# A change to a kernel

A Trainium2 kernel in Tile for eight cores. Each change is traced through the code before it is run; then its result is given, and at the end why.

## The inputs

From the reference program:

~~~python
kernel_name = 'mk_xattn_ffn_d2_seqx_r4_cc5652'
~~~

The reference program's inputs, by name, type and shape, before any split over the cores:

~~~text
x: bfloat16 [8, 512, 256]
ctx_1024: bfloat16 [8, 64, 256]
mask_Bx1x1xS2_ff0: bfloat16 [8, 1, 1, 64]
L0_xattn_wq: bfloat16 [256, 256]
L0_xattn_bq: bfloat16 [256]
L0_xattn_wk: bfloat16 [256, 256]
L0_xattn_bk: bfloat16 [256]
L0_xattn_wv: bfloat16 [256, 256]
L0_xattn_bv: bfloat16 [256]
L0_xattn_wo: bfloat16 [256, 256]
L0_xattn_bo: bfloat16 [256]
L0_ffn_w_router: bfloat16 [256]
L0_ffn_w_block: bfloat16 [256, 256]
L1_xattn_Wq: bfloat16 [256, 256]
L1_xattn_bq: bfloat16 [256]
L1_xattn_Wk: bfloat16 [256, 256]
L1_xattn_bk: bfloat16 [256]
L1_xattn_Wv: bfloat16 [256, 256]
L1_xattn_bv: bfloat16 [256]
L1_xattn_Wo: bfloat16 [256, 256]
L1_xattn_bo: bfloat16 [256]
L1_ffn_gate_w: bfloat16 [8, 256]
L1_ffn_gate_up_proj: bfloat16 [8, 2048, 256]
L1_ffn_down_proj: bfloat16 [8, 256, 1024]
~~~

## The kernel

This version passes the check below. Parts that the changes do not touch are left out, as marked.

~~~python
import contextlib
import numpy as np
import ml_dtypes
import concourse.bass as bass
from concourse import mybir
from concourse.dve_ops import TENSOR_TENSOR_REDUCE
from concourse.libnrt import CoreAddress, logical_to_physical_core_id
from concourse.replica_groups import get_dma_mask_from_physical
A = mybir.AluOpType
F = mybir.ActivationFunctionType
AX = mybir.AxisListType
f32 = mybir.dt.float32
f16 = mybir.dt.float16
# ... lines 14 to 36 left out
def kernel(tc, ins, outs):
# ... lines 38 to 42 left out
    with tc.tile_pool(name="wp", bufs=1) as wp, tc.tile_pool(name="sp", bufs=1) as sp, \
            tc.tile_pool(name="tp", bufs=2) as tp, contextlib.ExitStack() as front:
# ... lines 45 to 52 left out
        class InOrder:
            def __init__(self, eng):
                self.eng = eng
            def __getattr__(self, name):
                f = getattr(self.eng, name)
                return lambda *a, **k: seq(f(*a, **k))
        V, S, T, G = InOrder(nc.vector), InOrder(nc.scalar), InOrder(nc.tensor), InOrder(nc.gpsimd)
        def psS(dt=f32, n=1024):
            return ps.tile([128, n], dt, name="psS", tag="S", bufs=2)
        def psA(dt=f32, n=512):
            return ps.tile([128, n], dt, name="psA", tag="a", bufs=3)
        def psW(dt=f32, n=512):
            return ps.tile([128, n], dt, name="psW", tag="w", bufs=1)
        S.preload_act_table_set("natural_log_exp_and_others")
        xb = sp.tile([128, 4, 256], bf16, name="xb", tag="xh", bufs=3)
# ... lines 68 to 76 left out
        slots = {"L0_xattn_wk": (0, 0), "L0_xattn_wq": (0, 1), "L0_xattn_wv": (0, 2), "L0_xattn_wo": (0, 3), "L0_ffn_w_block": (1, 4),
                 "L1_xattn_Wk": (1, 0), "L1_xattn_Wq": (1, 1), "L1_xattn_Wv": (1, 2), "L1_xattn_Wo": (1, 3)}
        def load_w(name, eng):
            a, b = slots[name]
            t = wraw[a][:, b]
            eng.dma_start(out=t, in_=ins[name].rearrange("(a p) d -> p a d", p=128))
            return t
        def load_col(name, eng):
            t = wp.tile([128, 2], bf16, name="c_" + name)
            eng.dma_start(out=t[:], in_=ins[name].rearrange("(a p) -> p a", p=128))
            return t
        def load_row(name, eng):
            t = wp.tile([128, 256], bf16, name="r_" + name)
            eng.dma_start(out=t[:], in_=ins[name][:].unsqueeze(0).to_broadcast([128, 256]))
            return t
        wk0 = load_w("L0_xattn_wk", nc.scalar)
        wq0 = load_w("L0_xattn_wq", nc.scalar)
# ... lines 94 to 101 left out
        gur = sp.tile([128, 16, 256], bf16, name="gur", tag="pT", bufs=2)
        nc.sync.dma_start(out=gur[:], in_=ins["L1_ffn_gate_up_proj"].rearrange("e (a p) d -> p (e a) d", p=128))
        xr = sp.tile([128, 4, 256], f32, name="xr0", tag="xf", bufs=5)
        x1 = sp.tile([128, 4, 256], f32, name="x1", tag="xf", bufs=5)
        dnr = sp.tile([128, 2, 1024], bf16, name="dnr", tag="xf", bufs=5)
        nc.sync.dma_start(out=dnr[:], in_=ins["L1_ffn_down_proj"].rearrange("e (a p) d -> p (e a) d", p=128))
        wr = load_row("L0_ffn_w_router", nc.sync)
        wk1 = load_w("L1_xattn_Wk", nc.sync)
        bk1 = load_col("L1_xattn_bk", nc.sync)
        mk = sp.tile([128, 64], bf16, name="mk")
        nc.sync.dma_start(out=mk[:], in_=ins["mask_Bx1x1xS2_ff0"].rearrange("b o q k -> (b o q) k").to_broadcast([128, 64]))
        wv1 = load_w("L1_xattn_Wv", nc.sync)
        wo1 = load_w("L1_xattn_Wo", nc.sync)
        bv1 = load_col("L1_xattn_bv", nc.sync)
        bo1 = load_row("L1_xattn_bo", nc.sync)
        gw = sp.tile([8, 256], bf16, name="gw")
        nc.sync.dma_start(out=gw[:], in_=ins["L1_ffn_gate_w"][:, :])
        wb = load_w("L0_ffn_w_block", nc.sync)
        wq1 = load_w("L1_xattn_Wq", nc.sync)
        bq1 = load_col("L1_xattn_bq", nc.sync)
        iota = sp.tile([128, 1024], f16, name="iota")
        nc.sync.dma_start(out=iota[:], in_=iot[:, :].to_broadcast([128, 1024]))
        identb = ck[:, 0:128]
# ... lines 125 to 127 left out
        ones = ck2[:, 1024:1152]
        tri = ck2[:, 1152:1280]
        eps = sp.tile([128, 1], f32, name="eps")
        V.memset(eps[:], 1e-5)
        msb = []
        for L in range(2):
            msb.append([])
            for h in range(2):
                t = sp.tile([128, 2, 128], bf16, name="ms%d%d" % (L, h))
                G.memset(t[:], 0.0)
                if L:
                    G.memset(t[:, :, 64:67], 1.0)
                msb[-1].append(t)
        ident16 = sp.tile([128, 128], f16, name="ident16")
        ident32 = sp.tile([128, 128], f32, name="ident32")
        m2f = sp.tile([128, 2], f32, name="m2f")
        G.tensor_copy(ident16[:], identb)
        G.tensor_copy(m2f[:], m2[:, 0:32:16])
        def cols_f32(b, name):
            t = sp.tile([128, 2], f32, name=name)
            G.tensor_copy(t[:], b[:])
            return t
        def evac(eng, dst, src):
            if eng is S:
                S.copy(dst, src)
            else:
                eng.tensor_copy(dst, src)
        def transpose_w(w, o, eng, pt):
            for k in range(2):
                for a in range(2):
                    T.transpose(pt[:, k * 256 + a * 128:k * 256 + (a + 1) * 128], w[:, a, k * 128:(k + 1) * 128], identb)
            evac(eng, o.rearrange("p a d -> p (a d)"), pt[:])
        def k_mm(wkT, pk):
            for hh in range(2):
                for k in range(2):
                    T.matmul(pk[:, hh * 64:hh * 64 + 64], lhsT=wkT[:, k, hh * 128:(hh + 1) * 128], rhs=cT[:, k, 0, :], start=(k == 0), stop=(k == 1))
        def spread(kbd, hh, kt, eng):
            eng.tensor_tensor(kbd[:, hh], kt[:].unsqueeze(1).to_broadcast([128, 8, 64]), kmask.unsqueeze(2).to_broadcast([128, 8, 64]), op=A.mult)
        def prep_v(L, wvT, pv):
            for k in range(2):
                T.matmul(pv[:, 0:256], lhsT=cT[:, k].rearrange("p r c -> p (r c)"), rhs=wvT[:, k, :], start=(k == 0), stop=(k == 1))
            vbd = wp.tile([128, 8, 34], f16, name="vbd%d" % L)
            G.tensor_copy(vbd[:, :, 32:34], m2[:, 0:32:16].unsqueeze(1).to_broadcast([128, 8, 2]))
            for i in range(2):
                S.activation(vbd[:, :, i * 16:(i + 1) * 16], pv[:, 0:256].rearrange("p (j c) -> p j c", j=8)[:, :, i * 16:(i + 1) * 16], F.Copy, scale=m2f[:, i:i + 1])
            return vbd
        def prep_b(L, woT, bv, bo, pb):
            for k in range(2):
                T.matmul(pb[:, 0:256], lhsT=bv[:, k:k + 1].to_broadcast([128, 128]), rhs=woT[:, k, :], start=(k == 0), stop=False)
            T.matmul(pb[:, 0:256], lhsT=identb, rhs=bo[:], start=False, stop=True)
            bc = wp.tile([128, 256], f32, name="bc%d" % L)
# ... lines 179 to 188 stand in the diff
        def nbias(mv, rs, nb, a, b):
            V.scalar_tensor_tensor(nb[:, a:b], mv[:, a:b, 0], -1.0, rs[:, a:b], A.mult, A.mult)
        def ln_tiles(name):
            return (sp.tile([128, 4, 2], f32, name="mv" + name), sp.tile([128, 4], f32, name="rs" + name),
                    sp.tile([128, 4], f32, name="nb" + name))
        def apply(o, x, rs, nb, j, eng):
            if eng is S:
                S.activation(o[:, j, :], x[:, j, :], F.Identity, bias=nb[:, j:j + 1], scale=rs[:, j:j + 1])
            else:
                eng.tensor_scalar(o[:, j, :], x[:, j, :], rs[:, j:j + 1], nb[:, j:j + 1], A.mult, A.add)
        def to_T(xn, o, h, eng):
            pt = psA(f16, 512)
            for k in range(2):
                for i in range(2):
# ... lines 203 to 214 stand in the diff
                T.matmul(sc[:, hh * 512:(hh + 1) * 512], lhsT=qT[:, hh, j * 128:(j + 1) * 128], rhs=kbd[:, hh].rearrange("p h k -> p (h k)"), start=True, stop=(mrow is None))
                if mrow is not None:
                    T.matmul(sc[:, hh * 512:(hh + 1) * 512], lhsT=ones, rhs=mrow, start=False, stop=True)
# ... lines 218 to 228 stand in the diff
                o = sT[:, i * 256:(i + 1) * 256]
                T.matmul(o, lhsT=kbd[:, hh, 2 * i:2 * i + 2, :].rearrange("p h k -> p (h k)"), rhs=qT[:, hh, h * 256:(h + 1) * 256], start=True, stop=False)
                T.matmul(o, lhsT=indL[:, hh * 4 + i, :], rhs=mT[:, h * 256:(h + 1) * 256], start=False, stop=True)
            S.activation(pT[:, hh * 4:hh * 4 + 4, :].rearrange("p a c -> p (a c)"), sT[:], F.Exp)
        def pv_mm(pT, vbd, i):
            pc = psA()
            for jp in range(8):
                T.matmul(pc[:, jp * 34:(jp + 1) * 34], lhsT=pT[:, jp, i * 128:(i + 1) * 128], rhs=vbd[:, jp, :], start=True, stop=True)
            return pc[:, 0:272].rearrange("p (j c) -> p j c", j=8)
        def normalise(pcs, cn, h):
            rds = []
            for i in range(2):
                rds.append(tp.tile([128, 8, 2], f32, name="rdn"))
                V.reciprocal(rds[i][:], pcs[i][:, :, 32:34])
            for i in range(2):
                V.tensor_tensor(cn[:, 2 * h + i, :].rearrange("p (j s c) -> p j s c", j=8, s=2), pcs[i][:, :, 0:32].rearrange("p j (s c) -> p j s c", s=2), rds[i][:].unsqueeze(3).to_broadcast([128, 8, 2, 16]), op=A.mult)
        def o_mm(cT_, woT, h):
            po = psA()
            for i in range(2):
                for hh in range(2):
                    T.matmul(po[:, i * 256:(i + 1) * 256], lhsT=cT_[:, hh, (2 * h + i) * 128:(2 * h + i + 1) * 128], rhs=woT[:, hh, :], start=(hh == 0), stop=(hh == 1))
            return po
        def residual(xo, xres, po, h):
            V.tensor_tensor(xo[:, 2 * h:2 * h + 2, :].rearrange("p a d -> p (a d)"), po[:], xres[:, 2 * h:2 * h + 2, :].rearrange("p a d -> p (a d)"), op=A.add)
        xn0 = sp.tile([128, 4, 256], f16, name="xn0", tag="xh", bufs=3)
        xT0 = sp.tile([128, 2, 512], f16, name="xT0", tag="xT", bufs=2)
        mv, rs, nb = ln_tiles("a0")
        stats(xb, 0, mv)
        rstd(mv, rs, 0, 2)
        stats(xb, 1, mv)
        rstd(mv, rs, 2, 4)
        pt = psA(bf16, 512)
        for k in range(2):
            T.transpose(pt[:, k * 128:k * 128 + 64], cx[:, k * 128:(k + 1) * 128], identb[0:64, 0:64])
        cT = sp.tile([128, 2, 2, 64], bf16, name="cT")
        nbias(mv, rs, nb, 0, 2)
        V.tensor_copy(cT[:], pt[:].rearrange("p (k c) -> p k c", k=4)[:, 0:2, 0:64].unsqueeze(2).to_broadcast([128, 2, 2, 64]))
        apply(xn0, xb, rs, nb, 0, V)
# ... lines 267 to 276 stand in the diff
        for hh in (1, 0):
# ... lines 278 to 284 stand in the diff
        qT0 = sp.tile([128, 2, 512], f16, name="qT0", tag="qT", bufs=1)
        q_half(wq0T, xT0, qT0, bqf0, 0)
        q_half(wq0T, xT0, qT0, bqf0, 1)
        sc = [scores(qT0, kbd0, None, 0), scores(qT0, kbd0, None, 1)]
        rowmax(msb[0][0][:, 0, 0:16], sc[0])
        rowmax(msb[0][0][:, 1, 0:16], sc[1])
        G.tensor_copy(ident32[:], identb)
        transpose_w(wv0, wv0T, S, psW(bf16, 512))
        transpose_w(wo0, wo0T, S, psW(bf16, 512))
# ... lines 294 to 300 stand in the diff
        bc0 = prep_b(0, wo0T, bv0, bo0, psA())
        for j in range(4):
            G.tensor_tensor(xr[:, j, :], xb[:, j, :], bc0[:], op=A.add)
        mine = sp.tile([128, 4096], bf16, name="mine", tag="pT", bufs=2)
# ... lines 305 to 438 stand in the diff
        mr = sp.tile([128, 64], f32, name="mr")
        G.tensor_copy(mh[:, 0, :], mf[:])
        G.tensor_tensor(mr[:], mf[:], mh[:, 0, :], op=A.subtract)
        G.tensor_copy(mh[:, 1, :], mr[:])
        G.tensor_tensor(mh[:, 2, :], mr[:], mh[:, 1, :], op=A.subtract)
        def mask_rows(r0, name):
            m = sp.tile([128, 64], bf16, name=name)
            t = sp.tile([128, 3, 64], bf16, name=name + "t")
            for r in range(3):
                G.tensor_tensor(t[:, r, :], mh[:, r, :], identb[:, r0 + r:r0 + r + 1].to_broadcast([128, 64]), op=A.mult)
            G.tensor_tensor(m[:], t[:, 0, :], t[:, 1, :], op=A.add)
            G.tensor_tensor(m[:], m[:], t[:, 2, :], op=A.add)
            return m
        mrow = mask_rows(0, "mrow0")
        mr512 = sp.tile([128, 8, 64], bf16, name="mr512")
        G.tensor_copy(mr512[:], mrow[:].unsqueeze(1).to_broadcast([128, 8, 64]))
        mrow2 = mask_rows(64, "mrow2")
# ... lines 456 to 467 stand in the diff
        wo1T = wraw[1][:, 5]
        def gate_prep():
            pg = psW()
            for k in range(2):
                T.transpose(pg[:, k * 8:k * 8 + 8], gwc[:, k * 128:(k + 1) * 128], ident32[0:8, 0:8])
            S.copy(gtmp[:, :, 0:8], pg[:, 0:16].rearrange("p (k c) -> p k c", k=2))
            G.tensor_copy(gwT[:, :, 0:8], gtmp[:, :, 0:8])
            G.tensor_tensor(gwT[:, :, 8:16], gtmp[:, :, 0:8], gwT[:, :, 0:8], op=A.subtract)
            transpose_w(wo1, wo1T, S, psW(bf16, 512))
            pg = psW()
            for f in range(2):
                for k in range(2):
                    T.matmul(pg[:, f * 16:(f + 1) * 16], lhsT=wo1T[:, k, f * 128:(f + 1) * 128], rhs=gwT[:, k, :], start=(k == 0), stop=(k == 1))
            gt2 = sp.tile([128, 2, 16], f32, name="gt2")
            S.copy(gt2[:], pg[:, 0:32].rearrange("p (k c) -> p k c", k=2))
            G.tensor_tensor(gt2[:, :, 0:8], gt2[:, :, 0:8], gt2[:, :, 8:16], op=A.add)
            G.tensor_copy(wgT[:, :, 0:8], gt2[:, :, 0:8])
            G.tensor_tensor(wgT[:, :, 8:16], gt2[:, :, 0:8], wgT[:, :, 0:8], op=A.subtract)
        with tc.collective(replica_groups=GROUPS, shared_outs=[every[:], everd[:]], sems=1) as cc:
            (recv,) = cc.sems
            inc = cc.remote_dma_broadcast_einops(every[:], mine[:], remote_sem=recv, repeat="R p f -> S p R f")
            inc += cc.remote_dma_broadcast_einops(everd[:], mind[:], remote_sem=recv, repeat="R p f -> S p R f")
            cc.wait_inc(recv, inc, acquire=[every[:], everd[:]])
        xr1 = sp.tile([128, 4, 256], f32, name="xr1", tag="xf", bufs=5)
        x3 = sp.tile([128, 4, 256], f32, name="x3", tag="xf", bufs=5)
        xn2 = sp.tile([128, 4, 256], f16, name="xn2", tag="xh", bufs=3)
        xT2 = sp.tile([128, 2, 512], f16, name="xT2", tag="xT", bufs=2)
        hl = sp.tile([128, 2, 4, 256], f16, name="hl", tag="pT", bufs=2)
        mrow = mr512[:].rearrange("p h k -> p (h k)")
        def split_residual(j):
            G.tensor_tensor(xr1[:, j, :], x2[:, j, :], bc1[:], op=A.add)
            G.tensor_copy(hl[:, 0, j, :], xr1[:, j, :])
            G.tensor_tensor(hl[:, 1, j, :], xr1[:, j, :], hl[:, 0, j, :], op=A.subtract)
        merge(1)
        rstd(mv2, rs2, 0, 2)
        nbias(mv2, rs2, nb2, 0, 2)
        apply(xn2, x2, rs2, nb2, 1, S)
        apply(xn2, x2, rs2, nb2, 0, V)
        stats(x2, 1, mv2)
        rstd(mv2, rs2, 2, 4)
        to_T(xn2, xT2, 0, S)
        nbias(mv2, rs2, nb2, 2, 4)
        apply(xn2, x2, rs2, nb2, 3, S)
        apply(xn2, x2, rs2, nb2, 2, V)
        qT1 = sp.tile([128, 2, 512], f16, name="qT1", tag="qT", bufs=1)
        q_half(wq1, xT2, qT1, bqf1, 0)
        sc = [scores(qT1, kbd1, mrow, 0)]
        to_T(xn2, xT2, 1, V)
        q_half(wq1, xT2, qT1, bqf1, 1)
        sc.append(scores(qT1, kbd1, mrow, 1))
        mx = [sp.tile([128, 2, 16], f32, name="mx%d" % h) for h in range(2)]
        r1 = [sp.tile([128, 2, 16], f32, name="r1%d" % h) for h in range(2)]
        def split_max(h):
            ms = msb[1][h]
            G.tensor_copy(ms[:, :, 0:16], mx[h][:])
            G.tensor_tensor(r1[h][:], mx[h][:], ms[:, :, 0:16], op=A.subtract)
            G.tensor_copy(ms[:, :, 16:32], r1[h][:])
            G.tensor_tensor(ms[:, :, 32:48], r1[h][:], ms[:, :, 16:32], op=A.subtract)
        split_residual(0)
        split_residual(1)
        rowmax(mx[0][:, 0, :], sc[0])
        rowmax(mx[0][:, 1, :], sc[1])
        gate_prep()
        split_max(0)
        split_residual(2)
        sc.append(scores(qT1, kbd1, mrow, 2))
# ... lines 534 to 547 stand in the diff
            for k in range(2):
                for i in range(2):
                    T.transpose(pt[:, k * 256 + i * 128:k * 256 + (i + 1) * 128], hl[:, part, 2 * h + i, k * 128:(k + 1) * 128], ident16[:])
            evac(eng, xhl[h][:, part].rearrange("p k c -> p (k c)"), pt[:])
        exps(kbd1, qT1, ind1, mT1, pT1[1], 1, 0)
        residual_T(0, 0, V)
        exps(kbd1, qT1, ind1, mT1, pT1[1], 1, 1)
        residual_T(0, 1, V)
        cn1 = sp.tile([128, 4, 256], f16, name="cn1", tag="xh", bufs=3)
        cTx1 = sp.tile([128, 2, 512], f16, name="cTx1", tag="cTx", bufs=1)
        lg = sp.tile([128, 4, 8], f32, name="lg")
        top = sp.tile([128, 4, 8], f32, name="top")
        def gate(h):
            pl = psW()
            for i in range(2):
                j = 2 * h + i
                mm = [(xhl[h][:, part, k, i * 128:(i + 1) * 128], gwT[:, k, :]) for part in range(2) for k in range(2)]
                mm += [(cTx1[:, hh, j * 128:(j + 1) * 128], wgT[:, hh, :]) for hh in range(2)]
                for n, (l, r) in enumerate(mm):
                    T.matmul(pl[:, i * 16:(i + 1) * 16], lhsT=l, rhs=r, start=(n == 0), stop=(n == len(mm) - 1))
            V.tensor_reduce(lg[:, 2 * h:2 * h + 2, :], pl[:, 0:32].rearrange("p (a s e) -> p a e s", a=2, s=2), axis=AX.X, op=A.add)
            for j in (2 * h, 2 * h + 1):
                V.max(top[:, j, :], lg[:, j, :])
        pcs = [pv_mm(pT1[0], vbd1, 0), pv_mm(pT1[0], vbd1, 1)]
        normalise(pcs, cn1, 0)
        residual_T(1, 0, V)
        to_T(cn1, cTx1, 0, V)
        pcs = [pv_mm(pT1[1], vbd1, 0), pv_mm(pT1[1], vbd1, 1)]
        po0 = o_mm(cTx1, wo1, 0)
        normalise(pcs, cn1, 1)
        residual_T(1, 1, S)
        to_T(cn1, cTx1, 1, S)
        residual(x3, xr1, po0, 0)
        gate(0)
        mv3, rs3, nb3 = ln_tiles("g")
        gate(1)
        sl = sp.tile([128, 4, 8], f32, name="sl")
        slb = sp.tile([128, 4, 8], bf16, name="slb")
        e1 = sp.tile([128, 4, 8], f32, name="e1")
        V.tensor_tensor(slb[:], lg[:], top[:, :, 1:2].to_broadcast([128, 4, 8]), op=A.is_ge)
        po1 = o_mm(cTx1, wo1, 1)
        pr = psA()
        for j in range(4):
            T.matmul(pr[:, 32:40], lhsT=ones, rhs=slb[:, j, :], start=(j == 0), stop=(j == 3))
        T.matmul(pr[:, 0:32], lhsT=tri, rhs=slb[:].rearrange("p j e -> p (j e)"), start=True, stop=False)
        for j in range(3):
            T.matmul(pr[:, 8 * (j + 1):32], lhsT=ones, rhs=slb[:, j:j + 1, :].to_broadcast([128, 3 - j, 8]), start=False, stop=(j == 2))
        V.tensor_tensor(sl[:], lg[:], top[:, :, 1:2].to_broadcast([128, 4, 8]), op=A.is_ge)
        stats(x3, 0, mv3)
        rstd(mv3, rs3, 0, 2)
        ni = sp.tile([1, 8], mybir.dt.int32, name="ni")
        V.tensor_scalar(ni[:], pr[0:1, 32:40], 1.0, None, A.max)
        rl = sp.tile([128, 4, 8], f32, name="rl")
        V.scalar_tensor_tensor(rl[:], pr[:, 0:32].rearrange("p (j e) -> p j e", j=4), 1.0, sl[:], A.add, A.mult)
        cn8 = sp.tile([128, 8], f32, name="cn8")
        residual(x3, xr1, po1, 1)
        nbias(mv3, rs3, nb3, 0, 2)
        stats(x3, 1, mv3)
        V.tensor_copy(cn8[:], pr[:, 32:40])
        xn3h = sp.tile([128, 4, 256], bf16, name="xn3h", tag="xh", bufs=3)
        apply(xn3h, x3, rs3, nb3, 0, S)
        apply(xn3h, x3, rs3, nb3, 1, S)
        rstd(mv3, rs3, 2, 4)
        S.preload_act_table_set("silu_and_others")
        dd = sp.tile([128, 4], f32, name="dd")
        V.tensor_tensor(dd[:], top[:, :, 1], top[:, :, 0], op=A.subtract)
        nbias(mv3, rs3, nb3, 2, 4)
        apply(xn3h, x3, rs3, nb3, 2, V)
        apply(xn3h, x3, rs3, nb3, 3, V)
        V.tensor_tensor(dd[:], dd[:], rs3[:], op=A.mult)
# ... lines 618 to 626 left out
        V, S, T, G = nc.vector, nc.scalar, nc.tensor, nc.gpsimd
# ... lines 628 to 631 left out
        xg = [sp.tile([128, 2, 512], bf16, name="xg%d" % i, tag=t, bufs=1) for i, t in enumerate(("qT", "cTx"))]
        sgt = [sp.tile([128, 2, 512], bf16, name="sg%d" % i, tag="xT", bufs=2) for i in range(2)]
# ... lines 634 to 642 left out
        def gather(e, eng):
            for k in range(2):
                px = psY()
                for j in range(4):
                    seq(T.matmul(px[:].shape_from_register(sT[e]), lhsT=xn3h[:, j, k * 128:(k + 1) * 128], rhs=P[e % 2][:, j, :].shape_from_register(sT[e]), start=(j == 0), stop=(j == 3)))
                o = xg[e % 2][:, k, :]
                if eng is S:
                    seq(S.activation(o.shape_from_register(s1[e]), px[:].shape_from_register(s1[e]), F.Copy))
                else:
                    seq(V.tensor_copy(o.shape_from_register(sV[e]), px[:].shape_from_register(sV[e])))
        def gate_up(e, it):
            sg = sgt[it // 2 % 2][:, it % 2, :]
            pg = ps2.tile([128, 2, 512], f32, name="psG", tag="gu", bufs=3)
            for half in range(2):
                for k in range(2):
                    c0 = k * 2048 + half * 1024 + it * 128
                    seq(T.matmul(pg[:, half, :].shape_from_register(sT[e]), lhsT=every[:, e, c0:c0 + 128], rhs=xg[e % 2][:, k, :].shape_from_register(sT[e]), start=(k == 0), stop=(k == 1)))
            seq(S.activation(sg.shape_from_register(s1[e]), pg[:, 0, :].shape_from_register(s1[e]), F.Silu))
            seq(V.custom_op(TENSOR_TENSOR_REDUCE, out=actt[e % 2][:, it, :].shape_from_register(sV[e]), in0=pg[:, 1, :].shape_from_register(sV[e]), in1=sg.shape_from_register(sV[e]), s1=1.0))
        def down(e):
            for k in range(2):
                py = psY()
                for it in range(8):
                    seq(T.matmul(py[:].shape_from_register(sT[e]), lhsT=everd[:, e, it * 256 + k * 128:it * 256 + (k + 1) * 128], rhs=actt[e % 2][:, it, :].shape_from_register(sT[e]), start=(it == 0), stop=(it == 7)))
                seq(S.activation(yl[e % 2][:, k, :].shape_from_register(s1[e]), py[:].shape_from_register(s1[e]), F.Copy))
# ... lines 668 to 671 left out
        def offsets():
# ... lines 673 to 675 left out
            for i, d in enumerate((1, 2, 4)):
                a_, b_ = o2[:, i % 2, :], o2[:, (i + 1) % 2, :]
                seq(V.tensor_copy(b_[:, 0:d], a_[:, 0:d]))
                seq(V.tensor_tensor(b_[:, d:8], a_[:, d:8], a_[:, 0:8 - d], op=A.add))
# ... lines 680 to 685 left out
        def choices():
            seq(V.tensor_tensor(gk[:], rl[:], off.unsqueeze(1).to_broadcast([128, 4, 8]), op=A.add))
            seq(V.tensor_tensor(e1[:], lg[:], top[:, :, 0:1].to_broadcast([128, 4, 8]), op=A.is_ge))
            seq(V.tensor_tensor(g1[:], gk[:], e1[:], op=A.mult))
            seq(V.tensor_reduce(gs[:, 0, :], g1[:], axis=AX.X, op=A.add))
            seq(V.tensor_tensor(sl[:], sl[:], e1[:], op=A.subtract))
            seq(V.tensor_tensor(g1[:], gk[:], sl[:], op=A.mult))
            seq(V.tensor_reduce(gs[:, 1, :], g1[:], axis=AX.X, op=A.add))
            seq(S.activation(w2[:], dd[:], F.Tanh, scale=0.5))
            seq(V.tensor_scalar(w1[:], w2[:], -0.5, 0.5, A.mult, A.add))
            seq(V.tensor_scalar(w2[:], w2[:], 0.5, 0.5, A.mult, A.add))
        Pw = [sp.tile([128, 4, 512], f16, name="Pw%d" % i, tag="xf", bufs=5) for i in range(2)]
        PT = [sp.tile([128, 4, 512], f16, name="PT%d" % i, tag="xf", bufs=5) for i in range(2)]
        q1 = sp.tile([128, 512], f16, name="q1", tag="jk2")
        q2 = sp.tile([128, 512], f16, name="q2", tag="jk3")
        def combine_weights(i, j, eng):
            q = q1 if eng is V else q2
            w = Pw[i][:, j, :]
            io = iota[:, i * 512:(i + 1) * 512]
            return (lambda: seq(eng.tensor_scalar(q[:], io, gs[:, 0, j:j + 1], w1[:, j:j + 1], A.is_equal, A.mult)),
                    lambda: seq(eng.tensor_scalar(w, io, gs[:, 1, j:j + 1], w2[:, j:j + 1], A.is_equal, A.mult)),
                    lambda: seq(eng.tensor_tensor(w, q[:], w, op=A.add)))
        def combine_T(i, c):
            pt = psY(f16, 512)
# ... lines 710 to 747 left out
        for c in range(0, 8, 2):
            pt = psY(bf16, 512)
# ... lines 750 to 782 left out
~~~

## The check

Each version is built for the chip and then run in the instruction-level simulator with its race detector on. The run must end, and the outputs must be finite and agree with the reference within bounds. A version can fail by a data race, a semaphore race, a deadlock, NaN or inf, wrong values, a read of memory that it has not written, or a refusal by the build. The simulator fills memory that was never written with NaN and refuses most reads of bytes that still belong to an earlier tile. Tile gives a tile its slot at its first write; tiles of one tag take their slots in the order in which the code first writes them, while other ready work may be reordered; a deadlock over slots is found when the kernel is built. The race detector takes semaphore waits and drains, with what follows from them, as order. Queue order serves between TensorE's matmuls and transposes, except in the row-tile case below; on another engine it does not order a compute instruction's write after an earlier compute instruction's read, whatever the distance. It also counts as data races, when nothing orders them, two engines on one PSUM bank and 32-partition quadrant, reads included; two matmuls from different row tiles of one tiling mode into one bank and quadrant; and two Pool instructions in which different Q7 cores both read or both write the same 16 partitions, the cores being counted from each operand's start partition. A wait on an engine's compute instruction covers its earlier compute instructions. Most reads of SBUF or PSUM bytes last written under another tensor's name are refused, padding included.

## Change 1, to the kernel above

~~~diff
--- before.py
+++ after.py
@@ -179,10 +179,12 @@
             S.copy(bc[:], pb[:, 0:256])
             return bc
         def stats(x, h, mv):
+            sts = []
             for j in (2 * h, 2 * h + 1):
-                st = tp.tile([128, 6], f32, name="st", bufs=4)
-                V.bn_stats(st[:], x[:, j, :])
-                V.bn_aggr(mv[:, j, :], st[:])
+                sts.append(tp.tile([128, 6], f32, name="st", bufs=4))
+                V.bn_stats(sts[-1][:], x[:, j, :])
+            for i in range(2):
+                V.bn_aggr(mv[:, 2 * h + i, :], sts[i][:])
         def rstd(mv, rs, a, b):
             S.activation(rs[:, a:b], mv[:, a:b, 1], F.Ln, bias=eps[:])
             S.activation(rs[:, a:b], rs[:, a:b], F.Exp, scale=-0.5)
@@ -203,12 +205,12 @@
                     T.transpose(pt[:, k * 256 + i * 128:k * 256 + (i + 1) * 128], xn[:, 2 * h + i, k * 128:(k + 1) * 128], ident16[:])
             evac(eng, o[:, :, h * 256:(h + 1) * 256], pt[:].rearrange("p (k c) -> p k c", k=2))
         def q_half(wqT, xT, qT, bqf, h):
-            pq = psA()
+            pq = (psA(), psW() if h else psA())
             for hh in range(2):
                 for k in range(2):
-                    T.matmul(pq[:, hh * 256:(hh + 1) * 256], lhsT=wqT[:, k, hh * 128:(hh + 1) * 128], rhs=xT[:, k, h * 256:(h + 1) * 256], start=(k == 0), stop=(k == 1))
-            S.activation(qT[:, 0, h * 256:(h + 1) * 256], pq[:, 0:256], F.Identity, bias=bqf[:, 0:1])
-            V.tensor_scalar(qT[:, 1, h * 256:(h + 1) * 256], pq[:, 256:512], bqf[:, 1:2], None, A.add)
+                    T.matmul(pq[hh][:, 0:256], lhsT=wqT[:, k, hh * 128:(hh + 1) * 128], rhs=xT[:, k, h * 256:(h + 1) * 256], start=(k == 0), stop=(k == 1))
+            S.activation(qT[:, 0, h * 256:(h + 1) * 256], pq[0][:, 0:256], F.Identity, bias=bqf[:, 0:1])
+            V.tensor_scalar(qT[:, 1, h * 256:(h + 1) * 256], pq[1][:, 0:256], bqf[:, 1:2], None, A.add)
         def scores(qT, kbd, mrow, j):
             sc = psS()
             for hh in range(2):
@@ -218,11 +220,11 @@
             return sc
         def rowmax(o, sc):
             V.tensor_reduce(o, sc[:].rearrange("p (h k) -> p h k", h=16), axis=AX.X, op=A.max)
-        def max_T(ms, mT, h):
+        def max_T(ms, mT, h, eng):
             pm = psA(bf16, 512)
             for i in range(2):
                 T.transpose(pm[:, i * 128:(i + 1) * 128], ms[:, i, :], identb)
-            S.copy(mT[:, h * 256:(h + 1) * 256], pm[:, 0:256])
+            evac(eng, mT[:, h * 256:(h + 1) * 256], pm[:, 0:256])
         def exps(kbd, qT, indL, mT, pT, h, hh):
             sT = psS()
             for i in range(4):
@@ -267,10 +269,11 @@
         apply(xn0, xb, rs, nb, 1, V)
         wk0T, wq0T, wv0T, wo0T = (wtr[:, i] for i in range(4))
         transpose_w(wk0, wk0T, S, psA(bf16, 512))
+        transpose_w(wq0, wq0T, S, psW(bf16, 512))
         nbias(mv, rs, nb, 2, 4)
-        to_T(xn0, xT0, 0, S)
         pk = psA()
         k_mm(wk0T, pk)
+        to_T(xn0, xT0, 0, S)
         apply(xn0, xb, rs, nb, 2, V)
         kbd0 = wp.tile([128, 2, 8, 64], f16, name="kbd0")
         kts = [sp.tile([128, 64], f32, name="kt%d" % i) for i in range(4)]
@@ -278,7 +281,6 @@
             V.tensor_scalar(kts[hh][:], pk[:, hh * 64:hh * 64 + 64], bk0[:, hh:hh + 1], None, A.add)
         spread(kbd0, 1, kts[1], G)
         bqf0 = cols_f32(bq0, "bqf0")
-        transpose_w(wq0, wq0T, S, psW(bf16, 512))
         apply(xn0, xb, rs, nb, 3, V)
         spread(kbd0, 0, kts[0], V)
         to_T(xn0, xT0, 1, V)
@@ -294,7 +296,7 @@
         sc.append(scores(qT0, kbd0, None, 2))
         rowmax(msb[0][1][:, 0, 0:16], sc[2])
         mT0 = sp.tile([128, 512], bf16, name="mT0", tag="mT")
-        max_T(msb[0][0], mT0, 0)
+        max_T(msb[0][0], mT0, 0, S)
         sc.append(scores(qT0, kbd0, None, 3))
         rowmax(msb[0][1][:, 1, 0:16], sc[3])
         vbd0 = prep_v(0, wv0T, psA())
@@ -305,134 +307,46 @@
         mind = sp.tile([128, 2048], bf16, name="mind", tag="xf", bufs=5)
         every = sp.tile([128, 8, 4096], bf16, name="every", tag="every", bufs=1)
         everd = sp.tile([128, 8, 2048], bf16, name="everd")
-        def expert_T(n, eng):
-            pt = psW(bf16, 512)
-            if n < 8:
-                a, q = n // 4, n % 4
-                for i in range(4):
-                    T.transpose(pt[:, i * 128:(i + 1) * 128], gur[:, q * 4 + i, a * 128:(a + 1) * 128], identb)
-                evac(eng, mine[:, n * 512:(n + 1) * 512], pt[:])
+        def expert_T(n):
+            pt = psS(bf16, 2048)
+            if n < 4:
+                for q in (2 * n, 2 * n + 1):
+                    for i in range(4):
+                        T.transpose(pt[:, (q % 2) * 512 + i * 128:(q % 2) * 512 + (i + 1) * 128], gur[:, q % 4 * 4 + i, q // 4 * 128:(q // 4 + 1) * 128], identb)
+                S.copy(mine[:, n * 1024:(n + 1) * 1024], pt[:, 0:1024])
             else:
-                q = n - 8
-                for i in range(2):
-                    for a in range(2):
-                        T.transpose(pt[:, i * 256 + a * 128:i * 256 + (a + 1) * 128], dnr[:, a, (q * 2 + i) * 128:(q * 2 + i + 1) * 128], identb)
-                evac(eng, mind[:, q * 512:(q + 1) * 512], pt[:])
+                n -= 4
+                for q in (2 * n, 2 * n + 1):
+                    for i in range(2):
+                        for a in range(2):
+                            c0 = (q % 2) * 512 + i * 256 + a * 128
+                            T.transpose(pt[:, c0:c0 + 128], dnr[:, a, (q * 2 + i) * 128:(q * 2 + i + 1) * 128], identb)
+                S.copy(mind[:, n * 1024:(n + 1) * 1024], pt[:, 0:1024])
         pT0 = [sp.tile([128, 8, 256], f16, name="pT0%d" % h, tag="pTh", bufs=2) for h in range(2)]
         exps(kbd0, qT0, ind, mT0, pT0[0], 0, 0)
-        expert_T(0, V)
+        max_T(msb[0][1], mT0, 1, V)
         exps(kbd0, qT0, ind, mT0, pT0[0], 0, 1)
-        max_T(msb[0][1], mT0, 1)
-        expert_T(1, V)
+        kbd1 = wp.tile([128, 2, 8, 64], f16, name="kbd1")
+        pk = psW()
+        k_mm(wk1, pk)
+        for hh in range(2):
+            V.tensor_scalar(kts[2 + hh][:], pk[:, hh * 64:hh * 64 + 64], bk1[:, hh:hh + 1], None, A.add)
+        gst = sp.tile([8, 6], f32, name="gst")
+        gmv = sp.tile([8, 2], f32, name="gmv")
+        gwc = tp.tile([8, 256], f32, name="gwc", tag="jk", bufs=1)
+        V.bn_stats(gst[:], gw[:])
+        V.bn_aggr(gmv[:], gst[:])
         exps(kbd0, qT0, ind, mT0, pT0[1], 1, 0)
-        expert_T(2, V)
         wst = sp.tile([128, 6], f32, name="wst")
         wmv = sp.tile([128, 2], f32, name="wmv")
         V.bn_stats(wst[:], wr[:])
         V.bn_aggr(wmv[:], wst[:])
         wrc = sp.tile([128, 256], f32, name="wrc")
+        spread(kbd1, 0, kts[2], G)
+        spread(kbd1, 1, kts[3], G)
         G.tensor_scalar(wrc[:], wr[:], wmv[:, 0:1], None, A.subtract)
         exps(kbd0, qT0, ind, mT0, pT0[1], 1, 1)
-        expert_T(3, V)
-        cn0 = sp.tile([128, 4, 256], f16, name="cn0", tag="xh", bufs=3)
-        cTx0 = sp.tile([128, 2, 512], f16, name="cTx0", tag="cTx", bufs=1)
-        pcs = [pv_mm(pT0[0], vbd0, 0), pv_mm(pT0[0], vbd0, 1)]
-        expert_T(4, V)
-        normalise(pcs, cn0, 0)
-        to_T(cn0, cTx0, 0, V)
-        expert_T(5, V)
-        pcs = [pv_mm(pT0[1], vbd0, 0), pv_mm(pT0[1], vbd0, 1)]
-        po0 = o_mm(cTx0, wo0T, 0)
-        normalise(pcs, cn0, 1)
-        to_T(cn0, cTx0, 1, S)
-        residual(x1, xr, po0, 0)
-        mv1, rs1, nb1 = ln_tiles("f")
-        stats(x1, 0, mv1)
-        rstd(mv1, rs1, 0, 2)
-        po1 = o_mm(cTx0, wo0T, 1)
-        raw = sp.tile([128, 4], f32, name="raw")
-        def router(j):
-            jk = tp.tile([128, 256], f32, name="jk", bufs=1)
-            V.scalar_tensor_tensor(jk[:], x1[:, j, :], 1.0, wrc[:], A.mult, A.mult, accum_out=raw[:, j:j + 1])
-        router(0)
-        router(1)
-        residual(x1, xr, po1, 1)
-        expert_T(6, S)
-        xn1h = sp.tile([128, 4, 256], f16, name="xn1h", tag="xh", bufs=3)
-        xT1 = sp.tile([128, 2, 512], f16, name="xT1", tag="xT", bufs=2)
-        v1 = sp.tile([128, 4, 256], f32, name="v1", tag="xf", bufs=5)
-        scr = sp.tile([128, 4], f32, name="scr")
-        nscr = sp.tile([128, 4], f32, name="nscr")
-        nbias(mv1, rs1, nb1, 0, 2)
-        V.tensor_tensor(scr[:, 0:2], raw[:, 0:2], rs1[:, 0:2], op=A.mult)
-        apply(xn1h, x1, rs1, nb1, 1, S)
-        apply(xn1h, x1, rs1, nb1, 0, V)
-        pbs = psA()
-        def spread_scores(h):
-            for j in (2 * h, 2 * h + 1):
-                T.transpose(pbs[:, j * 128:(j + 1) * 128], scr[:, j:j + 1].to_broadcast([128, 128]), ident32[:])
-        spread_scores(0)
-        stats(x1, 1, mv1)
-        expert_T(7, S)
-        rstd(mv1, rs1, 2, 4)
-        router(2)
-        router(3)
-        S.preload_act_table_set("gelu_apprx_tanh_and_others")
-        nbias(mv1, rs1, nb1, 2, 4)
-        V.tensor_tensor(scr[:, 2:4], raw[:, 2:4], rs1[:, 2:4], op=A.mult)
-        V.tensor_scalar(nscr[:], scr[:], -1.0, None, A.mult)
-        spread_scores(1)
-        apply(xn1h, x1, rs1, nb1, 2, V)
-        apply(xn1h, x1, rs1, nb1, 3, G)
-        for j in range(4):
-            G.tensor_tensor(v1[:, j, :], x1[:, j, :], xn1h[:, j, :], op=A.add)
-        to_T(xn1h, xT1, 0, S)
-        def block(h):
-            ph = psA()
-            for i in range(2):
-                j = h * 2 + i
-                for k in range(2):
-                    T.matmul(ph[:, i * 256:(i + 1) * 256], lhsT=xT1[:, k, j * 128:(j + 1) * 128], rhs=wb[:, k, :], start=(k == 0), stop=(k == 1))
-            return ph
-        phs = [block(0)]
-        rankv = sp.tile([128, 2], f32, name="rankv")
-        ranks = sp.tile([128, 2], f32, name="ranks")
-        sel = [sp.tile([128, 2], f32, name="sel%d" % h) for h in range(2)]
-        for i in range(2):
-            jk2 = sp.tile([128, 512], bf16, name="jk2%d" % i, tag="jk2")
-            V.tensor_scalar(jk2[:], pbs[:], scr[:, i:i + 1], 0.0, A.is_gt, A.add, accum_out=rankv[:, i:i + 1])
-        for i in range(2):
-            jk2 = sp.tile([128, 512], bf16, name="jk3%d" % i, tag="jk3")
-            S.activation(jk2[:], pbs[:], F.Sign, bias=nscr[:, 2 + i:3 + i], accum_out=ranks[:, i:i + 1])
-        V.tensor_scalar(sel[0][:], rankv[:], 383.5, None, A.is_lt)
-        to_T(xn1h, xT1, 1, V)
-        V.tensor_scalar(sel[1][:], ranks[:], 256.0, None, A.is_lt)
-        ges = [sp.tile([128, 2, 256], f32, name="ge%d" % h, tag="ge%d" % h) for h in range(2)]
-        S.activation(ges[0][:].rearrange("p a d -> p (a d)"), phs[0][:], F.Gelu_apprx_tanh)
-        phs.append(block(1))
-        S.activation(ges[1][:].rearrange("p a d -> p (a d)"), phs[1][:], F.Gelu_apprx_tanh)
-        S.preload_act_table_set("natural_log_exp_and_others")
-        x2 = sp.tile([128, 4, 256], f32, name="x2", tag="xf", bufs=5)
-        mv2, rs2, nb2 = ln_tiles("a1")
-        V.tensor_tensor(ges[0][:], ges[0][:], xn1h[:, 0:2, :], op=A.subtract)
-        G.tensor_tensor(ges[1][:], ges[1][:], xn1h[:, 2:4, :], op=A.subtract)
-        def merge(h):
-            for i in range(2):
-                V.scalar_tensor_tensor(x2[:, 2 * h + i, :], ges[h][:, i, :], sel[h][:, i:i + 1], v1[:, 2 * h + i, :], A.mult, A.add)
-        merge(0)
-        stats(x2, 0, mv2)
-        for n in range(8, 12):
-            expert_T(n, S)
-        kbd1 = wp.tile([128, 2, 8, 64], f16, name="kbd1")
-        bkf1 = cols_f32(bk1, "bkf1")
-        bqf1 = cols_f32(bq1, "bqf1")
-        pk = psW()
-        k_mm(wk1, pk)
-        for hh in range(2):
-            S.activation(kts[2 + hh][:], pk[:, hh * 64:hh * 64 + 64], F.Identity, bias=bkf1[:, hh:hh + 1])
-            spread(kbd1, hh, kts[2 + hh], G)
-        vbd1 = prep_v(1, wv1, psW())
-        bc1 = prep_b(1, wo1, bv1, bo1, psW())
+        G.tensor_scalar(gwc[:], gw[:], gmv[:, 0:1], None, A.subtract)
         mf = sp.tile([128, 64], f32, name="mf")
         G.tensor_scalar(mf[:], mk[:], -1e9, None, A.mult)
         mh = sp.tile([128, 3, 64], bf16, name="mh")
@@ -456,12 +370,99 @@
         ind1 = sp.tile([128, 8, 128], bf16, name="ind1")
         for r in range(2):
             G.tensor_tensor(ind1[:, :, r * 64:(r + 1) * 64], ind[:, :, r * 64:(r + 1) * 64], mrow2[:].unsqueeze(1).to_broadcast([128, 8, 64]), op=A.add)
-        gst = sp.tile([8, 6], f32, name="gst")
-        gmv = sp.tile([8, 2], f32, name="gmv")
-        gwc = tp.tile([8, 256], f32, name="gwc", tag="jk", bufs=1)
-        V.bn_stats(gst[:], gw[:])
-        V.bn_aggr(gmv[:], gst[:])
-        G.tensor_scalar(gwc[:], gw[:], gmv[:, 0:1], None, A.subtract)
+        bqf1 = cols_f32(bq1, "bqf1")
+        cn0 = sp.tile([128, 4, 256], f16, name="cn0", tag="xh", bufs=3)
+        cTx0 = sp.tile([128, 2, 512], f16, name="cTx0", tag="cTx", bufs=1)
+        pcs = [pv_mm(pT0[0], vbd0, 0), pv_mm(pT0[0], vbd0, 1)]
+        normalise(pcs, cn0, 0)
+        expert_T(0)
+        to_T(cn0, cTx0, 0, V)
+        pcs = [pv_mm(pT0[1], vbd0, 0), pv_mm(pT0[1], vbd0, 1)]
+        po0 = o_mm(cTx0, wo0T, 0)
+        normalise(pcs, cn0, 1)
+        expert_T(1)
+        to_T(cn0, cTx0, 1, S)
+        residual(x1, xr, po0, 0)
+        mv1, rs1, nb1 = ln_tiles("f")
+        stats(x1, 0, mv1)
+        rstd(mv1, rs1, 0, 2)
+        po1 = o_mm(cTx0, wo0T, 1)
+        expert_T(2)
+        expert_T(3)
+        raw = sp.tile([128, 4], f32, name="raw")
+        def router(j):
+            jk = tp.tile([128, 256], f32, name="jk", bufs=1)
+            V.scalar_tensor_tensor(jk[:], x1[:, j, :], 1.0, wrc[:], A.mult, A.mult, accum_out=raw[:, j:j + 1])
+        router(0)
+        router(1)
+        residual(x1, xr, po1, 1)
+        xn1h = sp.tile([128, 4, 256], f16, name="xn1h", tag="xh", bufs=3)
+        xT1 = sp.tile([128, 2, 512], f16, name="xT1", tag="xT", bufs=2)
+        v1 = sp.tile([128, 4, 256], f32, name="v1", tag="xf", bufs=5)
+        scr = sp.tile([128, 4], f32, name="scr")
+        nscr = sp.tile([128, 4], f32, name="nscr")
+        nbias(mv1, rs1, nb1, 0, 2)
+        V.tensor_tensor(scr[:, 0:2], raw[:, 0:2], rs1[:, 0:2], op=A.mult)
+        apply(xn1h, x1, rs1, nb1, 1, G)
+        apply(xn1h, x1, rs1, nb1, 0, V)
+        pbs = [psA(), psA()]
+        def spread_scores(h):
+            for p in pbs:
+                for j in (2 * h, 2 * h + 1):
+                    T.transpose(p[:, j * 128:(j + 1) * 128], scr[:, j:j + 1].to_broadcast([128, 128]), ident32[:])
+        spread_scores(0)
+        stats(x1, 1, mv1)
+        rstd(mv1, rs1, 2, 4)
+        router(2)
+        router(3)
+        S.preload_act_table_set("gelu_apprx_tanh_and_others")
+        nbias(mv1, rs1, nb1, 2, 4)
+        V.tensor_tensor(scr[:, 2:4], raw[:, 2:4], rs1[:, 2:4], op=A.mult)
+        V.tensor_scalar(nscr[:], scr[:], -1.0, None, A.mult)
+        spread_scores(1)
+        apply(xn1h, x1, rs1, nb1, 2, V)
+        apply(xn1h, x1, rs1, nb1, 3, G)
+        for j in range(4):
+            G.tensor_tensor(v1[:, j, :], x1[:, j, :], xn1h[:, j, :], op=A.add)
+        to_T(xn1h, xT1, 0, S)
+        expert_T(4)
+        def block(h):
+            ph = psW() if h else psA()
+            for i in range(2):
+                j = h * 2 + i
+                for k in range(2):
+                    T.matmul(ph[:, i * 256:(i + 1) * 256], lhsT=xT1[:, k, j * 128:(j + 1) * 128], rhs=wb[:, k, :], start=(k == 0), stop=(k == 1))
+            return ph
+        phs = [block(0)]
+        expert_T(5)
+        rankv = sp.tile([128, 2], f32, name="rankv")
+        ranks = sp.tile([128, 2], f32, name="ranks")
+        sel = [sp.tile([128, 2], f32, name="sel%d" % h) for h in range(2)]
+        for i in range(2):
+            jk2 = sp.tile([128, 512], bf16, name="jk2%d" % i, tag="jk2")
+            V.tensor_scalar(jk2[:], pbs[0][:], scr[:, i:i + 1], 0.0, A.is_gt, A.add, accum_out=rankv[:, i:i + 1])
+        for i in range(2):
+            jk2 = sp.tile([128, 512], bf16, name="jk3%d" % i, tag="jk3")
+            S.activation(jk2[:], pbs[1][:], F.Sign, bias=nscr[:, 2 + i:3 + i], accum_out=ranks[:, i:i + 1])
+        V.tensor_scalar(sel[0][:], rankv[:], 383.5, None, A.is_lt)
+        to_T(xn1h, xT1, 1, V)
+        V.tensor_scalar(sel[1][:], ranks[:], 256.0, None, A.is_lt)
+        ges = [sp.tile([128, 2, 256], f32, name="ge%d" % h, tag="ge%d" % h) for h in range(2)]
+        S.activation(ges[0][:].rearrange("p a d -> p (a d)"), phs[0][:], F.Gelu_apprx_tanh)
+        phs.append(block(1))
+        S.activation(ges[1][:].rearrange("p a d -> p (a d)"), phs[1][:], F.Gelu_apprx_tanh)
+        S.preload_act_table_set("natural_log_exp_and_others")
+        x2 = sp.tile([128, 4, 256], f32, name="x2", tag="xf", bufs=5)
+        mv2, rs2, nb2 = ln_tiles("a1")
+        V.tensor_tensor(ges[0][:], ges[0][:], xn1h[:, 0:2, :], op=A.subtract)
+        G.tensor_tensor(ges[1][:], ges[1][:], xn1h[:, 2:4, :], op=A.subtract)
+        def merge(h):
+            for i in range(2):
+                V.scalar_tensor_tensor(x2[:, 2 * h + i, :], ges[h][:, i, :], sel[h][:, i:i + 1], v1[:, 2 * h + i, :], A.mult, A.add)
+        merge(0)
+        stats(x2, 0, mv2)
+        vbd1 = prep_v(1, wv1, psA())
+        bc1 = prep_b(1, wo1, bv1, bo1, psA())
         gwT = sp.tile([128, 2, 16], f16, name="gwT")
         wgT = sp.tile([128, 2, 16], f16, name="wgT")
         gtmp = sp.tile([128, 2, 16], f32, name="gtmp")
@@ -534,14 +535,14 @@
         rowmax(mx[1][:, 0, :], sc[2])
         mT1 = sp.tile([128, 512], bf16, name="mT1", tag="mT")
         sc.append(scores(qT1, kbd1, mrow, 3))
-        max_T(msb[1][0], mT1, 0)
+        max_T(msb[1][0], mT1, 0, S)
         rowmax(mx[1][:, 1, :], sc[3])
         split_max(1)
         split_residual(3)
         pT1 = [sp.tile([128, 8, 256], f16, name="pT1%d" % h, tag="pTh", bufs=2) for h in range(2)]
         exps(kbd1, qT1, ind1, mT1, pT1[0], 0, 0)
+        max_T(msb[1][1], mT1, 1, V)
         exps(kbd1, qT1, ind1, mT1, pT1[0], 0, 1)
-        max_T(msb[1][1], mT1, 1)
         xhl = [sp.tile([128, 2, 2, 256], f16, name="xhl%d" % h, tag="ge%d" % h) for h in range(2)]
         def residual_T(h, part, eng):
             pt = psW(f16, 512)
~~~

### Trace

1. The diff, hunk by hunk.
 - `stats`: both `bn_stats` come first, then both `bn_aggr`; tag `st`, bufs=4.
 - `q_half`: `pq` becomes two PSUM tiles; the second is `psW` for h=1.
 - `max_T`: gains an `eng` argument.
 - Layer 0 front: `transpose_w(wq0, ...)` moves up, and `to_T(xn0, xT0, 0, S)` moves after `k_mm`.
 - `expert_T`: six calls on `psS(bf16, 2048)` replace twelve on `psW`.
 - `kbd1`, `gst`, `gmv`, `gwc`, the mask rows, `ind1` and `bqf1` move ahead of `cn0`. `bkf1` disappears.
 - `pbs` becomes two `psA` tiles; `block(1)` takes `psW`; `vbd1` and `bc1` take `psA`.
 - Layer 1: `max_T` calls name their engine, and the second moves up.

2. `stats`: does any statistic get lost? For h=1, `sts[0]` holds j=2 and `sts[1]` holds j=3. `bn_aggr` writes `mv[:, 2, :]` and `mv[:, 3, :]`. Two live `st` tiles fit in four slots. The values are unchanged.

3. `q_half`: the parts for hh=0 and hh=1 each cover columns 0:256 of their own tile. Each runs k=0 with start and k=1 with stop. S reads `pq[0][:, 0:256]` and V reads `pq[1][:, 0:256]`, both written. The readers now sit in different banks. At h=0 two `psA` tiles are live out of three, and at h=1 one `psA` and one `psW`.

4. Layer 0 front: does the early `transpose_w(wq0, ...)` deprive anything? It fills `psW` and S evacuates it at once, and `wq0` was loaded by DMA. `pk` takes a `psA` slot, read later by V. `to_T` half 0 takes another and S evacuates it. Its reader `q_half(wq0T, xT0, qT0, bqf0, 0)` comes after. This closes.

5. `expert_T`: is the new coverage whole? n=0 takes q=0,1, giving columns 0:1024 of `mine`. n=3 takes q=6,7: q%4 is 2,3 and q//4 is 1, giving 3072:4096, the same mapping as the old a=n//4, q=n%4. Calls 4 and 5 become n=0,1 and fill `mind` 0:1024 and 1024:2048. The tile has 2048 × 2 = 4096 bytes, two banks, and the transposes write 1024 × 2 = 2048 bytes, one bank. They are 2-byte transposes with even runs, so the Trainium skill's page on PSUM puts each element at its own address. Earlier `psS` tiles have their readers issued before on V or S.

6. Tag `xf`, five slots, by first write: `dnr`, `xr`, `x1`, `v1`, then `mind` (at `expert_T(4)`), then `x2`. `x2` is the sixth and can take `xr`'s slot, because the last `xr` reader is `residual(x1, xr, po1, 1)` on V, earlier than `merge(0)`. Tag `pT` holds `gur` and `mine`; `hl` comes after `gur`'s last transpose in `expert_T(3)`. Neither closes a cycle.

7. `psA` around `pbs`: `pbs[0]` and `pbs[1]` hold two slots, `to_T(xn1h, xT1, 0, S)` uses the third, and `block(0)` follows its evacuation. `to_T(xn1h, xT1, 1, V)` needs one more. V's two comparisons release `pbs[0]` earlier on V, without needing that transpose. `block(1)` in `psW` needs `xT1` and `wb`. This closes as well.

8. Moved layer 1 preparation: `kbd1` needs `pk` from `k_mm(wk1, pk)`, with `wk1` and `cT` available. V adds `bk1[:, hh:hh + 1]`, a bf16 pointer scalar, which the Trainium skill's VectorE page allows at its own dtype. G works on SBUF only: `kts`, `wrc`, `gwc`.

9. `gwc = tp.tile([8, 256], f32, name="gwc", tag="jk", bufs=1)` now stands before `router`. Who else uses tag `jk` in `tp`? `router` has `jk = tp.tile([128, 256], f32, name="jk", bufs=1)`, with no explicit tag. Its variable name and its name are both `jk`, so the default tag is `jk`. Both tiles share one slot.

10. Order of first writes before the change: `jk` four times from `router(0..3)`, each released once its own instruction is done, then `gwc`. After the change: `G.tensor_scalar(gwc[:], gw[:], gmv[:, 0:1], None, A.subtract)` comes first, then `router(0)`'s write of `jk`. Can `gwc` be released before `router(0)`? Its last reader is in `gate_prep`: `T.transpose(pg[:, k * 8:k * 8 + 8], gwc[:, k * 128:(k + 1) * 128], ident32[0:8, 0:8])` for k=0 and k=1. `gate_prep()` is called only after `rowmax(mx[0][:, 1, :], sc[1])` in layer 1.

11. Could the scheduler pull those two transposes ahead of `router(0)`? T is `InOrder(nc.tensor)`, and every call goes through `seq`, so TensorE instructions keep code order. The body of `seq` is left out, but the class name and its use say this. Independently, the transposes come after `spread_scores(0)` on T. That reads `scr`, made by `V.tensor_tensor(scr[:, 0:2], raw[:, 0:2], rs1[:, 0:2], op=A.mult)`, and `raw` is written by `router(0)` and `router(1)`.

12. The cycle: `router(0)` waits for the one `jk` slot. The slot waits for `gwc`'s release. The release waits for the `gate_prep` transposes. Those wait, in T order, for `spread_scores(0)` and then layer 1's score matmuls. These wait for `raw` from `router(0)`. V is in order too, so everything after `router(0)` on V stands still. No trip count or timing opens it.

13. Remaining places: `max_T(msb[1][1], mT1, 1, V)` follows `split_max(1)` and fills `mT1` 256:512 before the h=1 `exps` reads it. In layer 0, `max_T(msb[0][1], mT0, 1, V)` follows both rowmax writes. `vbd1` and `bc1` in `psA` come after `pbs` has its readers. Nothing more is found.

14. Weighing: arithmetic, coverage and PSUM use hold up. The moved `gwc` takes the only `jk` slot across the routers whose results its own reader needs, certain on every schedule and met while the kernel is built. The forecast is a deadlock over slots.

Verdict before the run: it deadlocks (chance of passing: 3 in 100).

### Result

The version deadlocked.

~~~text
concourse.bass_interp.DeadlockException: Deadlock detected!
Tile jk_541 (needed by I-542, InstTensorScalarPtr from kernel.py::58) is waiting for a slot of tag 'jk' (without tag= or offset=, a tile's tag is its name) of pool 'tp' (bufs=1); all of that tag's slots are held by gwc_355.
If the tiles on a line above must be live at the same time, raise bufs= for their tag or give some of them another tag.
Core 0, ins I-544, InstTensorScalarPtr from kernel.py::58 deadlocked waiting for instruction I-542, InstTensorScalarPtr from kernel.py::58 to start in instruction I-544
Core 0, ins I-545, InstTensorTensor from kernel.py::58 deadlocked waiting for instruction I-544, InstTensorScalarPtr from kernel.py::58 to start in instruction I-545
Core 0, ins I-557, InstMatmult from kernels/tile_own_8a193
~~~

## Trying a fix

Step 12 found this fault, from steps 9 to 11. jk_541, needed by I-542, is router(0)'s tile; gwc_355 holds tag 'jk' of pool 'tp' (bufs=1). I-544 and I-545 follow in the cut message. gwc's first write must return behind the routers.

~~~diff
--- before.py
+++ after.py
@@ -334,5 +334,4 @@
         gst = sp.tile([8, 6], f32, name="gst")
         gmv = sp.tile([8, 2], f32, name="gmv")
-        gwc = tp.tile([8, 256], f32, name="gwc", tag="jk", bufs=1)
         V.bn_stats(gst[:], gw[:])
         V.bn_aggr(gmv[:], gst[:])
@@ -347,5 +346,4 @@
         G.tensor_scalar(wrc[:], wr[:], wmv[:, 0:1], None, A.subtract)
         exps(kbd0, qT0, ind, mT0, pT0[1], 1, 1)
-        G.tensor_scalar(gwc[:], gw[:], gmv[:, 0:1], None, A.subtract)
         mf = sp.tile([128, 64], f32, name="mf")
         G.tensor_scalar(mf[:], mk[:], -1e9, None, A.mult)
@@ -464,4 +462,6 @@
         vbd1 = prep_v(1, wv1, psA())
         bc1 = prep_b(1, wo1, bv1, bo1, psA())
+        gwc = tp.tile([8, 256], f32, name="gwc", tag="jk", bufs=1)
+        G.tensor_scalar(gwc[:], gw[:], gmv[:, 0:1], None, A.subtract)
         gwT = sp.tile([128, 2, 16], f16, name="gwT")
         wgT = sp.tile([128, 2, 16], f16, name="wgT")
~~~

All four router tiles are now first written and finished before gwc takes the slot, and gate_prep still reads gwc later. The early bn_stats and bn_aggr stay, and no SBUF is added, so no space total grows. The remaining risk is a second fault hidden behind the build's deadlock, such as in the xf rotation with mind before x2 or in the psA slots around pbs. Counting both gives no cycle, so a pass is likely. Chance of passing: 88 in 100.

The patched version passed the check.

The run confirms that `gwc`, written behind the four router calls, closes the deadlock for the check and that the other hunks pass together, none tested alone; nothing ran on a chip. The patch cures the fault and gives up only the early `gwc` write, back before `gwT`. The cause's "must return behind the routers" is too strong: a separate slot would also break the cycle.

## Why change 1 failed

A slot passes to its next holder only after the present holder's last access, and a bufs=1 tag has no second slot to offer. So no access of the present holder may wait for a result of the next one. The message shows the waiting tile and the holder; the code shows the way back to the routers. Before the change `gwc` was written after all four router calls, whose tiles have no reader beyond their own instruction, so the slot was free in time.

On a chip. The build stops while the instructions are being ordered, so no program exists and nothing reaches a chip.

The trace in hindsight. Steps 9, 10 and 12 decided it: shared tag, reversed first-write order, and the chain back through `spread_scores(0)`. Step 6 holds: `mind` is first written by `expert_T(4)`, after `v1`, and `xr` has had its last reader before `x2` is written. Step 11's use of `seq` rested on left-out lines, and after "Independently" it gives no reason of its own for the order: the `gate_prep` transposes read only `gwc` and `ident32`. The printed code still has such an order. Their output `pg` takes the one `psW` slot after the `psW` tile of `q_half(wq1, xT2, qT1, bqf1, 1)`, whose input comes through `x2`, `sel[1]` and `ranks` from `pbs[1]`, which `spread_scores` fills from the routers' `raw`. The rest of the change is supported by the patched version, which keeps those hunks.

To carry over. When a tile's allocation and first write move earlier, list every tile of its tag, default names included, and check that none of its accesses depends on the tile that takes over its slot, which for bufs=1 is the next tile of the tag.
